# A change to a kernel

A Trainium2 kernel in raw Bass. Each change is traced through the code before it is run; then its result is given, and at the end why.

## The inputs

From the reference program:

~~~python
kernel_name = 'mk_recurrent_d4_jaxref_r8_e2b9bb'
~~~

The reference program's inputs, by name, type and shape:

~~~text
L0_attn_x: float32 [8, 256, 128]
L0_attn_qk_w: float32 [128, 256]
L0_attn_qk_b: float32 [256]
L0_attn_lepe_w: float32 [3, 128, 128]
L0_attn_lepe_b: float32 [128]
L0_ffn_in_proj_w: float32 [384, 128]
L0_ffn_in_proj_b: float32 [384]
L0_ffn_out_w: float32 [128, 128]
L0_ffn_out_b: float32 [128]
L0_ffn_ln1_g: float32 [128]
L0_ffn_ln1_b: float32 [128]
L0_ffn_router_w: float32 [8, 128]
L0_ffn_router_b: float32 [8]
L0_ffn_w1: float32 [8, 128, 128]
L0_ffn_b1: float32 [8, 128]
L0_ffn_w2: float32 [8, 128, 128]
L0_ffn_b2: float32 [8, 128]
L0_ffn_ln2_g: float32 [128]
L0_ffn_ln2_b: float32 [128]
L1_attn_ln_scale: float32 [128]
L1_attn_ln_bias: float32 [128]
L1_attn_W_hidden: float32 [128, 512]
L1_attn_b_hidden: float32 [512]
L1_attn_W_qk: float32 [128, 128]
L1_attn_b_qk: float32 [128]
L1_attn_os_weight: float32 [2, 128]
L1_attn_os_bias: float32 [2, 128]
L1_attn_W_out: float32 [256, 128]
L1_attn_b_out: float32 [128]
L1_ffn_Wr: float32 [128, 8]
L1_ffn_br: float32 [8]
L1_ffn_W1: float32 [8, 128, 512]
L1_ffn_b1: float32 [8, 512]
L1_ffn_W2: float32 [8, 512, 128]
L1_ffn_b2: float32 [8, 128]
L1_ffn_gamma: float32 [128]
L1_ffn_beta: float32 [128]
L1_ffn_token_mask: int32 [4, 256]
L2_attn_Wq: float32 [128, 128]
L2_attn_bq: float32 [128]
L2_attn_Wk: float32 [128, 128]
L2_attn_bk: float32 [128]
L2_attn_Wv: float32 [128, 128]
L2_attn_bv: float32 [128]
L2_ffn_wf: float32 [128, 128]
L2_ffn_uf: float32 [128, 128]
L2_ffn_bf: float32 [128]
L2_ffn_wi: float32 [128, 128]
L2_ffn_ui: float32 [128, 128]
L2_ffn_bi: float32 [128]
L2_ffn_wc: float32 [128, 128]
L2_ffn_uc: float32 [128, 128]
L2_ffn_bc: float32 [128]
L2_ffn_wo: float32 [128, 128]
L2_ffn_uo: float32 [128, 128]
L2_ffn_bo: float32 [128]
L2_ffn_in_c: float32 [128]
L3_attn_Wr: float32 [128, 2]
L3_attn_br: float32 [2]
L3_attn_step_bias: float32 [3]
L3_attn_ln1_g: float32 [128]
L3_attn_ln1_b: float32 [128]
L3_attn_ln2_g: float32 [128]
L3_attn_ln2_b: float32 [128]
L3_attn_ls1: float32 [128]
L3_attn_ls2: float32 [128]
L3_attn_Wqkv: float32 [128, 384]
L3_attn_Wout: float32 [128, 128]
L3_attn_Wgate: float32 [128, 128]
L3_attn_Win_ssm: float32 [128, 256]
L3_attn_conv_w: float32 [128, 1, 4]
L3_attn_conv_b: float32 [128]
L3_attn_Wout_ssm: float32 [128, 128]
L3_attn_Wg: float32 [128, 8]
L3_attn_W1: float32 [8, 128, 256]
L3_attn_W2: float32 [8, 256, 128]
L3_attn_W3: float32 [8, 128, 256]
L3_ffn_norm_scale: float32 [128]
L3_ffn_gate_w: float32 [128, 8]
L3_ffn_gate_b: float32 [8]
L3_ffn_mlp1_w: float32 [8, 128, 512]
L3_ffn_mlp1_b: float32 [8, 512]
L3_ffn_mlp2_w: float32 [8, 256, 128]
L3_ffn_mlp2_b: float32 [8, 128]
~~~

## The kernel

This version passes the check below. Parts that the changes do not touch are left out, as marked.

~~~python
import numpy as np
import concourse.bass as bass
from concourse import mybir
from concourse.alu_op_type import AluOpType as ALU
F32 = mybir.dt.float32
BF16 = mybir.dt.bfloat16
I32 = mybir.dt.int32
ACT = mybir.ActivationFunctionType
AX = mybir.AxisListType.X
P = 128
C = 128
NB, NS = 8, 256
NT = NB * NS // P
TOK = NB * NS
E = 8
# ... lines 16 to 18 left out
TILES = 40
# ... lines 20 to 24 left out
    def up(self):
        self.total[0] += 1
        return self.sem, self.step
    def at(self, k):
        return self.sem, (self.base + k + 1) * self.step
    def now(self):
        return self.sem, self.total[0] * self.step
# ... lines 32 to 43 left out
def take(lane, steps=1):
    for _ in range(steps):
        next(lane, None)
# ... lines 47 to 50 left out
def grow(ap, n):
    return ap.unsqueeze(1).broadcast_to((ap.shape[0], n, ap.shape[1]))
def grow_in(ap, n):
    return ap.unsqueeze(2).broadcast_to((ap.shape[0], ap.shape[1], n))
class Pack:
    def __init__(self, fields):
        self.at, n = {}, 0
# ... lines 58 to 63 left out
        return self
    def __getitem__(self, name):
        a, b = self.at[name]
# ... lines 67 to 73 stand in the diff
R0 = [("lepe_b", 128), ("out_b", 128), ("ln1_g", 128), ("ln1_b", 128),
      ("router_b", 8), ("b2", 1024)]
W1 = [("hidden", 512), ("qk", 128), ("out", 256), ("router", 8), ("ln_g", 1), ("ln_b", 1), ("qk_b", 1),
# ... lines 77 to 130 left out
        self.t1_ids = sb("t1", [P, NT, C + 2])
        self.t1 = self.t1_ids[:, :, 0:C]
# ... lines 133 to 147 left out
        self.k8 = [sb(f"byexpert{i}", [P, NT, E]) for i in range(8)]
# ... lines 149 to 155 left out
        self.digits = sb("digits", [P, 8], I32)
# ... lines 157 to 171 left out
        self.rows = dt("rows", (TOK, C), F32, kind="Internal").ap()
        self.parts = [dt(f"{n}_parts", (3 * 8, NB, 16 * NS), BF16, kind="Internal").ap() for n in "qk"]
        self.D, self.A, self.G = self.sig("dve_step"), self.sig("act_step"), self.sig("pool_step")
    def sbuf(self, name, shape, dt=F32):
        return self.nc.alloc_sbuf_tensor(name, shape, dt)
    def sig(self, name, step=1):
        name = self.same.get(name, name)
        if name not in self.signals:
            self.signals[name] = ([0], self.nc.alloc_semaphore(f'{len(self.signals)}_{name}'))
        return Mark(*self.signals[name], step)
    def bank(self, i, n=512):
        return self.banks[:, i * 512:i * 512 + n]
# ... lines 184 to 195 left out
        self.D, self.A, self.G = n.D, n.A, n.G
# ... lines 197 to 222 left out
class Start(Stage):
# ... lines 224 to 229 left out
    def load(self, name, pack, rows=False):
        dst, src = pack.tensor[:, pack.start:pack.start + pack.width], self.n.ins[name]
        self.sync.dma_start(dst, src.broadcast_to((P, pack.width)) if rows else src).then_inc(*self.n.w_in[name].up())
    def sp(self):
# ... lines 234 to 241 left out
        clear = lambda i, tiles: sp.dma_start((n.ys if i == 1 else n.xs)[i].rearrange("(t p) c -> p t c", p=P),
                                              grow(n.zero[:, 0:C + (1, 0, 2, 1)[i]], tiles)).then_inc(*n.cleared[i].up())
# ... lines 244 to 287 left out
class Norm(Stage):
# ... lines 289 to 294 left out
        self.factors, self.rows_d, self.rows_a = n.sig("norm_factors"), n.sig("norm_rows_d"), n.sig("norm_rows_a")
# ... lines 296 to 301 left out
    def tile(self, t):
        for s in self.source(t):
            self.vector.wait_ge(*s)
    def dve(self):
        n, v, D, st = self.n, self.vector, self.D, self.n.stats
# ... lines 307 to 312 left out
        v.tensor_tensor(diff, st[:, :, 1], st[:, :, 4], ALU.subtract).then_inc(*D.up())
# ... lines 314 to 323 left out
        v.scalar_tensor_tensor(out=nmr, in0=both, scalar=-0.5, in1=rstd, op0=ALU.mult, op1=ALU.mult).then_inc(*self.factors.up())
# ... lines 325 to 327 left out
        v.wait_ge(*self.factors.at(0))
        for t in range(NT):
            if t % 3 != 2:
                v.tensor_scalar(self.dst[:, t, :], self.src[:, t, :], rstd[:, t:t + 1], nmr[:, t:t + 1], ALU.mult,
                                ALU.add).then_inc(*self.rows_d.up())
                yield
        if self.gain is not None:
            d = self.dst[:, 0:11, :]
            v.wait_ge(*self.rows_d.at(10))
            v.wait_ge(*self.rows_a.at(4))
            v.tensor_tensor(d, d, grow(self.gain, 11), ALU.mult).then_inc(*D.up())
            v.wait_ge(*D.now())
            v.tensor_tensor(d, d, grow(self.bias, 11), ALU.add).then_inc(*self.gained_d.up())
        yield
    def act(self):
# ... lines 343 to 348 left out
        a.wait_ge(*self.factors.at(0))
        for t in range(2, NT, 3):
            a.activation(self.dst[:, t, :], self.src[:, t, :], ACT.Identity, bias=nmr[:, t:t + 1],
                         scale=rstd[:, t:t + 1]).then_inc(*self.rows_a.up())
            yield
    def pool(self):
        if self.gain is not None:
            g, G, d = self.gpsimd, self.G, self.dst[:, 11:NT, :]
            g.wait_ge(*self.rows_d.at(10))
            g.wait_ge(*self.rows_a.at(4))
            g.tensor_tensor(d, d, grow(self.gain, NT - 11), ALU.mult).then_inc(*G.up())
            g.wait_ge(*G.now())
            g.tensor_tensor(d, d, grow(self.bias, NT - 11), ALU.add).then_inc(*self.gained_p.up())
        yield
class Norms(Stage):
# ... lines 364 to 366 left out
    def setup(self):
        n = self.n
        self.factors, self.rows_d, self.rows_a = n.sig("norm_factors"), n.sig("norm_rows_d"), n.sig("norm_rows_a")
        self.variance, self.root = n.sig("norm_variance"), n.sig("norm_root")
        flat = [n.k8[i][:, 0:4, :].rearrange("p t e -> p (t e)") for i in (5, 6)]
# ... lines 372 to 383 left out
    def on_dve(self, dst, which, t):
        rstd, nmr = self.factor(which, t)
        self.vector.tensor_scalar(dst[:, t, :], self.n.x[:, t, :], rstd, nmr, ALU.mult, ALU.add).then_inc(*self.rows_d.up())
    def on_act(self, dst, which, t):
        rstd, nmr = self.factor(which, t)
        self.scalar.activation(dst[:, t, :], self.n.x[:, t, :], ACT.Identity, bias=nmr, scale=rstd).then_inc(*self.rows_a.up())
    def late(self, t):
        self.on_act(self.n.xn, 0, t)
    def dve(self):
        n, v, D, st = self.n, self.vector, self.D, self.n.stats
# ... lines 394 to 401 left out
        v.tensor_tensor(diff, st[:, :, 1], st[:, :, 4], ALU.subtract).then_inc(*D.up())
# ... lines 403 to 414 left out
        v.scalar_tensor_tensor(out=f[:, 2:4, :], in0=grow(both, 2), scalar=-0.5, in1=f[:, 0:2, :], op0=ALU.mult,
                               op1=ALU.mult).then_inc(*self.factors.up())
        yield
        v.wait_ge(*self.factors.at(0))
# ... lines 419 to 424 left out
    def act(self):
        act_root(self.n, self.rstd, self.var, self.variance.at(0), self.root)
        yield
        self.scalar.wait_ge(*self.factors.at(0))
# ... lines 429 to 432 left out
class Turn(Stage):
# ... lines 434 to 444 left out
        return self.out_a.at([p for p in range(4) if p not in self.by_dve].index(q))
    def pe(self):
# ... lines 447 to 449 left out
        for q in range(4):
            ps = n.bank(self.use_banks[q])
# ... lines 452 to 459 left out
    def shaped(self, q):
        d, ps = self.dst(q), self.n.bank(self.use_banks[q])
        return d, ps if len(d.shape) == 2 else ps.rearrange("p (b n) -> p b n", n=NS)
    def dve(self):
        v = self.vector
        for q in self.by_dve:
            d, ps = self.shaped(q)
# ... lines 467 to 469 left out
            v.tensor_copy(d, ps).then_inc(*self.out_d.up())
            yield
    def act(self):
        a = self.scalar
        for q in (p for p in range(4) if p not in self.by_dve):
            d, ps = self.shaped(q)
# ... lines 476 to 478 left out
            if self.gain is None:
                a.activation(d, ps, ACT.Copy).then_inc(*self.out_a.up())
            else:
                a.activation(d, ps, ACT.Identity, bias=self.bias, scale=self.gain).then_inc(*self.out_a.up())
# ... lines 483 to 507 left out
class Router(Stage):
# ... lines 509 to 511 left out
        self.lg_mm, self.lg, self.top, self.asked, self.summed, self.placed, self.tiles, self.t_exp = (
            n.sig(f"route_{s}") for s in ("logits_mm", "logits", "top", "asked", "summed", "placed", "tiles", "exp"))
# ... lines 514 to 529 left out
        n, v, D = self.n, self.vector, self.D
# ... lines 531 to 552 left out
        n, v, D, t = self.n, self.vector, self.D, self.n.v[9][:, :]
# ... lines 554 to 566 left out
    def pe_prefix(self, k, marks, bank):
        pe, ps = self.tensor, self.n.bank(bank)
        flat = marks[:, :, :].rearrange("p t e -> p (t e)")
# ... lines 570 to 572 left out
    def dve_prefix(self, k, out, bank):
        n, v, D, ps = self.n, self.vector, self.D, self.n.bank(bank)
        tot = n.k8[5][:, :, :].rearrange("p t e -> p (t e)")
        incl = n.k8[7][:, :, :].rearrange("p t e -> p (t e)")
# ... lines 577 to 580 left out
        v.tensor_tensor_scan(incl, self.c["scan_mask"], tot, 0.0, ALU.mult, ALU.add).then_inc(*D.up())
# ... lines 582 to 587 left out
        v, D, u = self.vector, self.D, self.n.k8[3][:, :, :]
# ... lines 589 to 592 left out
    def dve_slots(self, ohs, route, bank, pause=0):
        n, v, D = self.n, self.vector, self.D
# ... lines 595 to 603 left out
        n, v, D = self.n, self.vector, self.D
        idx, gates, expert_of = n.routes[route]
        at = n.k8[6][:, :, :]
# ... lines 607 to 615 left out
        v.tensor_tensor_scan(end, self.c["ones"][:, 0:E], rounded, 0.0, ALU.mult, ALU.add).then_inc(*D.up())
# ... lines 617 to 628 left out
                        self.c["tile_start"][0:1, :].unsqueeze(2).broadcast_to((1, TILES, E)), ALU.is_le).then_inc(*D.up())
# ... lines 630 to 636 left out
    def __init__(self, n, name, rows, table, route, fan, sources, limit=None, second=None, ids=None, pace=None, gates=None):
        self.ids, self.pace, self.gates = ids, pace, gates
        self.rows, self.table, self.route, self.fan, self.sources, self.limit = rows, table, route, fan, sources, limit
# ... lines 640 to 654 left out
                g.tensor_copy(self.ids, self.c["row_id"]).then_inc(*self.G.up())
# ... lines 656 to 728 left out
        n, v, D = self.n, self.vector, self.D
# ... lines 730 to 739 left out
class GeluExperts(Stage):
    F, NF, TILES, RETURNS = 128, 1, 23, 16
# ... lines 742 to 753 left out
        cut = lambda first, k: [n.work[:, first + 128 * i:first + 128 * i + 128] for i in range(k)]
        self.rows = [n.work[:, (C + 1) * i:(C + 1) * (i + 1)] for i in range(4)]
        self.hT, self.wb, self.aT, self.yb = (cut(516 + 512 * i, k) for i, k in enumerate((4, 4, 4, self.RETURNS)))
    def returned(self, g):
        every = len(self.row_out)
        return self.row_out[g % every].at(4 * (g // every) + (3 if 4 * g + 4 <= self.TILES else 2))
# ... lines 760 to 778 left out
        pe, N, bank, tb, yb = self.tensor, self.TILES, self.n.bank, self.turn_banks, self.y_banks
# ... lines 780 to 864 left out
class FullExperts(Stage):
# ... lines 866 to 869 left out
    def setup(self):
# ... lines 871 to 875 left out
        w, flat = n.work, [a[:, :, :].rearrange("p t c -> p (t c)") for a in (n.g, n.t1_ids)]
        self.rows = [flat[k // NT][:, k % NT * 128:k % NT * 128 + 128] for k in range(20)]
# ... lines 878 to 887 left out
        at = 0
# ... lines 889 to 986 left out
class HeadsAttention(Stage):
    PROJ = (("k", 0), ("k", 1), ("q", 0), ("k", 2), ("k", 3), ("q", 1), ("q", 2), ("q", 3))
    def setup(self):
# ... lines 990 to 998 left out
        t1, g = (a[:, :, :].rearrange("p t c -> p (t c)") for a in (n.t1_ids, n.g))
# ... lines 1000 to 1006 left out
    def made(self, k):
        before = sum(self.pooled(i) for i in range(k))
# ... lines 1009 to 1020 left out
    def pe(self):
        n, pe, c, wq, bank = self.n, self.tensor, self.c, self.n.w0["qkv"], self.n.bank
# ... lines 1023 to 1035 left out
        for k in range(32):
            prod = self.prods[k % 6]
            pe.wait_ge(*self.made(k))
            if k < 16:
                t, sg = k // 2, k % 2
                for half in range(2):
                    ps = bank(2 + 2 * (t // 4) + half)[:, t % 4 * 128:t % 4 * 128 + 128]
# ... lines 1043 to 1067 left out
        n, v, D = self.n, self.vector, self.D
# ... lines 1069 to 1139 left out
        at = [3600]
# ... lines 1141 to 1154 left out
        n, pe, bank = self.n, self.tensor, self.n.bank
# ... lines 1156 to 1208 left out
        n, v, D, c = self.n, self.vector, self.D, self.c
# ... lines 1210 to 1307 left out
        n, v, D = self.n, self.vector, self.D
        heads = lambda a: a.rearrange("p (r h e) -> p r h e", r=4, e=16)
        rows = lambda a: a.rearrange("p (r c) -> p r c", c=C)
# ... lines 1311 to 1361 left out
        n, v, D = self.n, self.vector, self.D
# ... lines 1363 to 1380 left out
        n, v, D = self.n, self.vector, self.D
# ... lines 1382 to 1391 left out
    def tile(self, t):
        n, v, D, four = self.n, self.vector, self.D, slice(t, t + 4)
        if t % 4 == 0:
            for s in self.source(t):
                v.wait_ge(*s)
            v.tensor_tensor(n.t1[:, four, :], n.t1[:, four, :], n.g[:, four, :], ALU.add).then_inc(*D.up())
            v.wait_ge(*D.now())
# ... lines 1399 to 1421 left out
    rows = LinearRows(n, features, conv)
# ... lines 1423 to 1542 left out
class RowMap(Stage):
    TILES = TOK * 5 // 4 // P
# ... lines 1545 to 1547 left out
    def setup(self):
        n, T = self.n, 2 * NT
        self.tiles, self.rows, self.slots, self.mm, self.made = (n.sig(f"map_{s}") for s in ("tiles", "rows", "slots", "mm", "made"))
        flat, t1 = n.work[:, 6656:8704], n.t1_ids[:, :, :].rearrange("p t c -> p (t c)")
# ... lines 1552 to 1554 left out
        self.both, self.flat = both, t1[:, 384:384 + T * self.TILES].bitcast(BF16)
# ... lines 1556 to 1576 left out
        n, v, D, T, N = self.n, self.vector, self.D, 2 * NT, self.TILES
# ... lines 1578 to 1667 left out
        n, v, D, c, CAP = self.n, self.vector, self.D, self.c, self.CAP
# ... lines 1669 to 1684 left out
        v.tensor_copy(n.digits[:, :], c["digits"]).then_inc(*D.up())
# ... lines 1686 to 1779 left out
    def tile(self, t):
        n, v, D, q = self.n, self.vector, self.D, slice(t, t + 4)
        if t % 4:
            return
        for s in self.source(t):
            v.wait_ge(*s)
        if t < 12:
            for k in range(t, t + 4):
                v.scalar_tensor_tensor(out=n.t1[:, k, :], in0=n.t1[:, k, :], scalar=self.gate(0, k), in1=n.xn[:, k, :], op0=ALU.mult,
                                       op1=ALU.add).then_inc(*D.up())
        else:
            v.wait_ge(*self.first.at(3))
            v.tensor_tensor(n.t1[:, q, :], n.t1[:, q, :], n.xn[:, q, :], ALU.add).then_inc(*D.up())
        v.wait_ge(*self.second.at(t + 3))
        v.wait_ge(*D.now())
        v.tensor_tensor(n.t1[:, q, :], n.t1[:, q, :], n.g[:, q, :], ALU.add).then_inc(*D.up())
        v.wait_ge(*D.now())
# ... lines 1797 to 1885 left out
        n, v, D, st = self.n, self.vector, self.D, self.st
# ... lines 1887 to 1929 left out
class RotaryWeights(Stage):
    def setup(self):
        self.mm, self.n.rotated = self.n.sig("rotary_weights_mm"), self.n.sig("rotary_weights")
    def pe(self):
        n, pe, w2, ps = self.n, self.tensor, self.n.w2, self.n.bank(7)
# ... lines 1935 to 2022 left out
        n, v, D = self.n, self.vector, self.D
# ... lines 2024 to 2066 left out
    recurrence.after = [before.done(0), before.done(NT - 1)]
# ... lines 2068 to 2073 left out
    fill.after = [recurrence.done(NT - 1)]
    n.run(fill)
    return recurrence
class HeadSpace(Stage):
# ... lines 2078 to 2121 left out
    def pe_pass1(self, s, bank):
        n, pe, b, h = self.n, self.tensor, s // 16, s % 16
        q, k, ps = self.qs[b % 2], self.ks[b % 2], n.bank(bank)
# ... lines 2125 to 2139 left out
    def pe_maxima(self, b, half, bank=5):
# ... lines 2141 to 2147 left out
    def dve_maxima(self, b, half, bank=5):
        v, D, mp, m = self.vector, self.D, self.mparts[half], self.n.bank(bank)[0:16, 0:128]
# ... lines 2150 to 2154 left out
        v.tensor_tensor(self.resid, m, mp[:, 0, :], ALU.subtract).then_inc(*D.up())
# ... lines 2156 to 2158 left out
        v.tensor_tensor(mp[:, 2, :], self.resid, mp[:, 1, :], ALU.subtract).then_inc(*self.mp.up())
# ... lines 2160 to 2166 left out
class HeadParts(Stage):
# ... lines 2168 to 2214 left out
    def act_values(self, j):
        n, a = self.n, self.scalar
        a.wait_ge(*self.v_mm.at(j))
        a.activation(n.t1[:, 4 * j:4 * j + 4, :], n.bank(4 + j % 2).rearrange("p (r c) -> p r c", c=C), ACT.Copy).then_inc(*self.values.up())
    def dve(self):
        n, v = self.n, self.vector
        for k in range(10):
            u = k - 1
            if 0 <= u < 8:
# ... lines 2224 to 2226 left out
                v.tensor_tensor(self.rs[u % 2], n.bank(4 + u % 2), self.three[u % 3][:, 0, :], ALU.subtract).then_inc(*self.rest.up())
            u = k - 2
            if u >= 0:
# ... lines 2230 to 2232 left out
                v.tensor_tensor(q3[:, 2, :], self.rs[u % 2], q3[:, 1, :], ALU.subtract).then_inc(*self.low.up())
# ... lines 2234 to 2249 left out
class HeadFill(Stage):
    def sp(self):
# ... lines 2252 to 2255 left out
        first, rows = heads.FILLED, P - heads.FILLED
        for dst, src in ((heads.ks, n.bf16_ones), (heads.qs, n.zero[:, 0:128])):
            for d in dst:
                sp.dma_start(d[first:P, :].bitcast(F32).rearrange("p (k n) -> p k n", n=128),
                             grow(src[first:P, :], 16)).then_inc(*heads.filled.up())
        for V in heads.Vs:
            sp.dma_start(V.rearrange("p r h x -> p (r h x)").rearrange("p (k n) -> p k n", n=128), grow(n.zero[:, 0:128], 8)).then_inc(
# ... lines 2263 to 2313 left out
class Gates3(Stage):
    def setup(self):
# ... lines 2316 to 2322 left out
        flat = n.xn[:, :, :].rearrange("p t c -> p (t c)")
        self.sgb, self.zb, self.xcb = (flat[:, 512 * i:512 * i + 512] for i in (1, 2, 3))
    def pe(self):
        n, pe, w3, bank = self.n, self.tensor, self.n.w3, self.n.bank
# ... lines 2327 to 2362 left out
        rows = lambda x: x.rearrange("p (r c) -> p r c", c=C)
# ... lines 2364 to 2390 left out
    def dve(self):
        n, v, D, w3, r3 = self.n, self.vector, self.D, self.n.w3, self.n.r3
# ... lines 2393 to 2395 left out
        v.tensor_tensor(self.hl, n.bank(3, NT * 2).rearrange("p (t n) -> p t n", n=2), grow(r3["halt_b"], NT), ALU.add).then_inc(*self.lg.up())
        yield
        yield
        for j in range(4):
# ... lines 2400 to 2406 left out
            if j == 2:
# ... lines 2408 to 2412 left out
                v.tensor_tensor(rem, rem, h, ALU.subtract).then_inc(*D.up())
# ... lines 2414 to 2420 left out
            v.scalar_tensor_tensor(out=self.xcb, in0=n.bank(1), scalar=w3["conv_b"], in1=self.sgb, op0=ALU.add,
                                   op1=ALU.mult).then_inc(*self.gated.up())
            v.wait_ge(*self.gated.at(j))
# ... lines 2424 to 2428 left out
class RouteFfn(Router):
# ... lines 2430 to 2444 left out
    def act(self):
# ... lines 2446 to 2450 left out
        a.wait_ge(*self.top.at(0))
# ... lines 2452 to 2454 left out
    def dve(self):
        n, v, D, r3 = self.n, self.vector, self.D, self.n.r3
# ... lines 2457 to 2462 left out
        v.tensor_tensor(n.v[8][:, :], n.v[7][:, :], n.v[6][:, :], ALU.subtract).then_inc(*self.top.up())
        yield from self.dve_slots([n.k8[1], n.k8[2]], 1, 0, 2)
class HeadsSoftmax(Stage):
# ... lines 2466 to 2469 left out
    def pe(self):
        n, pe, h, bank, w3 = self.n, self.tensor, self.h, self.n.bank, self.n.w3
        for s in self.free:
            pe.wait_ge(*s)
        for s in range(128 + 9):
# ... lines 2475 to 2477 left out
            if s < 128:
                q, k, ps = h.qs[b % 2], h.ks[b % 2], bank(2 + s % 3)
# ... lines 2480 to 2523 left out
            if m >= 0 and m % 16 == 15:
                pe.wait_ge(*h.otT.at(m // 16))
# ... lines 2526 to 2534 stand in the diff
            if s == 124:
                self.mix.pe_prefix(0)
            self.experts.beside_pe(s)
            yield
    def dve(self):
        n, v, h, bank = self.n, self.vector, self.h, self.n.bank
# ... lines 2541 to 2543 left out
        mix = self.mix
        factors, choose, gates, place = mix.dve_factors(0), mix.dve_choose(0), mix.dve_gates(0), mix.dve_place_group(0)
        for s in range(128 + 9):
# ... lines 2547 to 2566 left out
            if m >= 0 and m % 16 == 15:
                mb = m // 16
                v.wait_ge(*h.vals.at(mb))
                v.wait_ge(*h.out_mm.at(mb))
# ... lines 2571 to 2587 stand in the diff
    def act(self):
        n, a, h, bank = self.n, self.scalar, self.h, self.n.bank
        for s in self.free:
# ... lines 2591 to 2593 left out
        for s in range(128 + 9):
            if s < 128:
# ... lines 2596 to 2598 left out
                a.activation(h.PT[s % 8], bank(2 + s % 3), ACT.Exp, scale=float(np.float32(8.0) ** np.float32(-0.5))).then_inc(*h.exp.up())
# ... lines 2600 to 2607 left out
            if m >= 0 and m % 16 == 15:
                if m // 16:
                    a.wait_ge(*h.out_mm.at(m // 16 - 1))
                a.wait_ge(*h.ot_t.at(m // 16))
# ... lines 2612 to 2621 stand in the diff
    def pool(self):
        n, g, G, h = self.n, self.gpsimd, self.G, self.h
        for s in self.free:
            g.wait_ge(*s)
        g.wait_ge(*G.now())
        send, blend = self.sent.pool(), self.blend
        def some(k):
            for _ in range(k):
                next(send, None)
        def values(b):
            if b >= 2:
                g.wait_ge(*h.pv.at(4 * (b - 2) + 3))
            g.tensor_copy(h.Vs[b % 2][:, :, :, 0:8], n.t1[:, 2 * b:2 * b + 2, :].rearrange("p r (h x) -> p r h x", h=16)).then_inc(*h.vals.up())
# ... lines 2635 to 2648 stand in the diff
        for s in self.free:
            sp.wait_ge(*s)
        for s in range(128):
# ... lines 2652 to 2661 left out
class Blend(Stage):
# ... lines 2663 to 2665 left out
    def setup(self):
        n = self.n
        self.based, self.gated, self.made, self.made_d = (n.sig(f"blend_{s}") for s in ("based", "gated", "made", "d"))
# ... lines 2669 to 2674 left out
    def rows(self, b):
        n, g, two, steps = self.n, self.gpsimd, slice(2 * b, 2 * b + 2), self.gated
        t_, s_ = n.t1[:, two, :], n.s[:, two, :]
        g.wait_ge(*n.heads.out.at(b))
        g.tensor_tensor(t_, t_, n.g[:, two, :], ALU.mult).then_inc(*steps.up())
        g.wait_ge(*steps.now())
        g.tensor_tensor(t_, t_, grow_in(n.alpha[:, two], C), ALU.mult).then_inc(*steps.up())
        g.wait_ge(*steps.now())
        g.wait_ge(*self.based.at(b))
        g.tensor_tensor(s_, s_, t_, ALU.add).then_inc(*self.made.up())
    def early(self, t):
        n, v = self.n, self.vector
        v.wait_ge(*self.done(t))
        v.bn_stats(n.stats[:, t, :], n.s[:, t, :]).then_inc(*self.D.up())
    def dve(self):
        n, v, two = self.n, self.vector, slice(14, 16)
        v.wait_ge(*n.heads.out.at(7))
        v.tensor_tensor(n.t1[:, two, :], n.t1[:, two, :], n.g[:, two, :], ALU.mult).then_inc(*self.D.up())
        v.wait_ge(*self.D.now())
        v.wait_ge(*self.based.at(7))
        for t in (14, 15):
            v.scalar_tensor_tensor(out=n.s[:, t, :], in0=n.t1[:, t, :], scalar=n.alpha[:, t:t + 1], in1=n.s[:, t, :], op0=ALU.mult,
                                   op1=ALU.add).then_inc(*self.made_d.up())
        yield
class MixRoute(Router):
    GROUPS, ROOM, PACE = ((0, 8), (8, 16)), 2048, 4
    def __init__(self, n, blend):
        self.blend = blend
        super().__init__(n)
    def setup(self):
        super().setup()
        n = self.n
# ... lines 2707 to 2719 stand in the diff
        n, pe, bank = self.n, self.tensor, (1, r)[g]
        for s in free:
            pe.wait_ge(*s)
        for k in range(4):
            t = 8 * g + 4 * r + k
            pe.wait_ge(*self.row(t))
            ins = pe.transpose(n.bank(bank)[:, k * 128:(k + 1) * 128], n.t1[:, t, :], self.c["ident"])
        ins.then_inc(*self.turned.up())
    def act_rows(self, g):
        n, a = self.n, self.scalar
        a.wait_ge(*self.factors.at(g))
        for t in range(*self.GROUPS[g]):
            if t % 3 == 2:
                a.activation(n.t1[:, t, :], n.s[:, t, :], ACT.Identity, bias=n.v[5][:, t:t + 1],
                             scale=n.v[4][:, t:t + 1]).then_inc(*self.rows_a.up())
    def act_turned(self, g, r):
        n, a, first = self.n, self.scalar, 8 * g + 4 * r
        a.wait_ge(*self.turned.at(2 * g + r))
        a.activation(n.g[:, first:first + 4, :], n.bank((1, r)[g]).rearrange("p (t c) -> p t c", c=C), ACT.Identity,
                     bias=n.w3["ln2_b"], scale=n.w3["ln2_g"]).then_inc(*self.copied.up())
# ... lines 2740 to 2743 left out
            for k in range(4 * r, 4 * r + 4):
                ins = pe.matmul(n.bank(1 - g)[:, k * E:(k + 1) * E], n.g[:, 8 * g + k, :], w, start=True, stop=True)
        ins.then_inc(*self.lg_mm.up())
# ... lines 2747 to 2752 stand in the diff
        ins.then_inc(*self.summed.up())
    def act_exps(self, g):
        n, a, T = self.n, self.scalar, self.group(g)
        lg, p2 = n.k8[0][:, T, :], n.v[1][:, T]
# ... lines 2757 to 2760 left out
    def dve_factors(self, g):
        n, v, D, T = self.n, self.vector, self.D, self.group(g)
# ... lines 2763 to 2765 left out
        v.tensor_tensor(diff, st[:, :, 1], st[:, :, 4], ALU.subtract).then_inc(*D.up())
# ... lines 2767 to 2793 left out
            v.scalar_tensor_tensor(out=y, in0=t, scalar=1.5, in1=y, op0=ALU.add, op1=ALU.mult).then_inc(*D.up())
            yield
# ... lines 2796 to 2801 stand in the diff
                v.tensor_scalar(n.t1[:, t, :], n.s[:, t, :], n.v[4][:, t:t + 1], n.v[5][:, t:t + 1], ALU.mult,
                                ALU.add).then_inc(*self.rows_d.up())
                yield
    def dve_first(self):
        v, D = self.vector, self.D
        v.tensor_scalar(self.bases[0], self.c["iota8"], float(self.ROOM), None, ALU.mult).then_inc(*D.up())
        for m in self.marks:
            v.tensor_scalar(m[:, 8, :], self.c["iota8"], 0.0, None, ALU.mult).then_inc(*D.up())
    def dve_choose(self, g):
        n, v, D, T = self.n, self.vector, self.D, self.group(g)
        lg, first, second, u, l2 = (n.k8[i][:, T, :] for i in (0, 1, 2, 3, 4))
        top, next_, low, p2 = (n.v[i][:, T] for i in (6, 7, 8, 1))
        io = grow(self.c["iota8"], 8)
# ... lines 2815 to 2817 left out
        for cur, m, oh in ((lg, top, first), (l2, next_, second)):
# ... lines 2819 to 2837 left out
        v.tensor_tensor(self.marks[g][:, 0:8, :], first, second, ALU.add).then_inc(*self.asked.up())
        yield
        v.tensor_tensor(lg, lg, grow_in(top, E), ALU.subtract).then_inc(*self.less.up())
        yield
        v.tensor_tensor(p2, next_, top, ALU.subtract).then_inc(*self.p2.up())
        yield
    def dve_gates(self, g):
        n, v, D, T = self.n, self.vector, self.D, self.group(g)
        lg, gates = n.k8[0][:, T, :], n.routes[0][1]
# ... lines 2847 to 2863 left out
        v.tensor_tensor(gates[:, 0, T], Z, sm, ALU.mult).then_inc(*self.gated.up())
        v.tensor_tensor(gates[:, 1, T], p2, sm, ALU.mult).then_inc(*self.gated.up())
        yield
    def dve_place_group(self, g):
        n, v, D, T = self.n, self.vector, self.D, self.group(g)
# ... lines 2869 to 2876 stand in the diff
            v.tensor_tensor(u, n.k8[1 + i][:, T, :], at, ALU.mult).then_inc(*D.up())
            v.wait_ge(*D.now())
            v.tensor_reduce(out, u, AX, ALU.add).then_inc(*D.up())
# ... lines 2880 to 2882 left out
    def dve_tiles(self):
        n, v, D = self.n, self.vector, self.D
        first, rounded, end, past = (n.e8[i][:, :] for i in range(4))
        expert_of, tf = n.routes[0][2], n.tile_f[:, :, :]
        v.tensor_tensor(end, end, first, ALU.subtract).then_inc(*D.up())
# ... lines 2888 to 2895 left out
        v.tensor_tensor_scan(end, self.c["ones"][:, 0:E], rounded, 0.0, ALU.mult, ALU.add).then_inc(*D.up())
        v.tensor_scalar(past, rounded, -1.0, float(self.ROOM), ALU.mult, ALU.add).then_inc(*D.up())
        v.wait_ge(*D.now())
        v.tensor_tensor(tf, end[0:1, :].unsqueeze(1).broadcast_to((1, TILES, E)),
                        self.c["tile_start"][0:1, :].unsqueeze(2).broadcast_to((1, TILES, E)), ALU.is_le).then_inc(*D.up())
# ... lines 2901 to 2911 left out
        v.tensor_tensor(n.row_of[:, :], n.tile_n[:, :], self.c["tile_start"][0:1, :], ALU.add).then_inc(*self.tiles.up())
        yield
    def pool_group(self, g):
        n, p, T = self.n, self.gpsimd, self.group(g)
# ... lines 2916 to 2918 left out
        p.wait_ge(*self.gated.at(2 * g + 1))
        p.wait_ge(*self.placed.at(2 * g + 1))
        for j in range(2):
# ... lines 2922 to 2926 left out
            else:
                p.tensor_copy(ids, self.c["row_id"][:, T]).then_inc(*self.G.up())
            p.wait_ge(*self.G.now())
            for k, t in enumerate(range(*self.GROUPS[g])):
                if k % self.PACE == 0 and k:
                    p.wait_ge(*self.sent.at(16 * g + 8 * j + k - 1))
                p.indirect_dma_start(n.xs[2][:, :], bass.IndirectOffsetOnAxis(ap=idx[:, j, t:t + 1], axis=0),
# ... lines 2934 to 2940 stand in the diff
        self.begin, self.route, self.mix, self.after = begin, route, mix, after
        super().__init__(n)
    def setup(self):
        n, wk = self.n, self.n.work
        self.row_in = [n.sig(f"expert_in{u}", 16) for u in range(8)]
        self.row_out = [n.sig(f"expert_back{u}", 16) for u in range(self.RETURNS // 4)]
# ... lines 2947 to 2951 left out
        cut = lambda first, w, k=4: [wk[:, first + w * i:first + w * i + w] for i in range(k)]
        self.rows, self.hT, self.ha, self.hm, self.at_, self.yb = (
            cut(*x) for x in ((0, C + 2, 8), (1040, C), (1552, 512), (4096, 512), (6144, 256, 3), (6912, C, self.RETURNS)))
        self.at_ += cut(3600, 256, 1)
    def ffn(self, t):
        return t < self.FFN
# ... lines 2958 to 2969 left out
    def returned(self, g):
        every = len(self.row_out)
        return self.row_out[g % every].at(2 * (g // every) + 1)
# ... lines 2973 to 2978 left out
    def sp(self):
# ... lines 2980 to 2982 left out
        def rows(t):
            if t < self.TILES:
                if t == self.FFN:
                    sp.wait_ge(*self.mix.sent_done())
                    sp.wait_ge(*self.mix.tiles.at(1))
                if t >= 8:
                    sp.wait_ge(*self.turned.at(t - 8))
                    sp.wait_ge(*self.told(t - 8))
                if self.ffn(t):
                    src = n.xs[3][t * P:(t + 1) * P, :]
                else:
                    k = t - self.FFN
                    src = n.xs[2][bass.ds(sp.value_load(n.row_of[0:1, k:k + 1], min_val=0, max_val=134 * P), P), :]
                sp.dma_start(self.rows[t % 8][:, 0:src.shape[1]], src).then_inc(*self.row_in[t % 8].up())
# ... lines 2997 to 3002 left out
    def pe_turn(self, t):
# ... lines 3004 to 3011 left out
        if t == self.ALONE:
            pe.wait_ge(*self.mix.placed.at(3))
        pe.wait_ge(*self.row_in[t % 8].at(t // 8))
        pe.transpose(self.turn_bank(t), self.rows[t % 8][:, 0:C], self.c["ident"]).then_inc(*self.turned.up())
    def pe_load(self, t):
# ... lines 3017 to 3021 left out
        if t == self.FFN:
            pe.wait_ge(*self.mix.tiles.at(0))
# ... lines 3024 to 3068 left out
    def act_turned(self, t):
        n, a, w3 = self.n, self.scalar, self.n.w3
        if t < self.TILES:
            gain, bias = (w3["norm"], 0.0) if self.ffn(t) else (w3["ln2_g"], w3["ln2_b"])
            a.wait_ge(*self.prod1.at(t - 4))
            a.wait_ge(*self.turned.at(t))
            a.activation(self.hT[t % 4], self.turn_bank(t), ACT.Identity, scale=gain, bias=bias).then_inc(*self.xT.up())
# ... lines 3076 to 3140 left out
    def dve_y(self, m):
        n, v = self.n, self.vector
        if m % 2 == 0 and m >= self.RETURNS:
            v.wait_ge(*self.returned((m - self.RETURNS) // 2))
# ... lines 3145 to 3148 left out
        else:
            k = m - self.FFN
            v.wait_ge(*self.told(m))
            v.tensor_scalar(self.yb[m % self.RETURNS], self.y_bank(m), n.gate_of[:, k:k + 1], None, ALU.mult).then_inc(*self.y.up())
# ... lines 3153 to 3170 left out
    def pool(self):
        g, n = self.gpsimd, self.n
        for _ in self.mix.pool_group(1):
            pass
        for t in range(self.TILES):
            if t % 2 == 0 and t >= 2 * len(self.row_out):
                g.wait_ge(*self.returned(t // 2 - len(self.row_out)))
            ys = n.ys[3] if self.ffn(t) else n.ys[2]
            g.wait_ge(*self.told(t))
# ... lines 3180 to 3185 stand in the diff
        self.blend, self.mix, self.experts = blend, mix, experts
        super().__init__(n)
    def begin(self, eng):
        for s in self.experts.after:
            eng.wait_ge(*s)
    def pe(self):
        e, m = self.experts, self.mix
# ... lines 3193 to 3281 left out
class FfnGate(Stage):
    def __init__(self, n, rows, got, sent, idle, pause):
        self.rows, self.got, self.sent, self.idle, self.pause = rows, got, sent, idle, pause
# ... lines 3285 to 3291 left out
    def early(self, t):
        n, v = self.n, self.vector
        v.scalar_tensor_tensor(out=n.s[:, t, :], in0=n.s[:, t, :], scalar=n.wsum[:, t:t + 1], in1=n.xn[:, t, :], op0=ALU.mult,
                               op1=ALU.add).then_inc(*self.early_made.up())
        if t == 0:
            v.wait_ge(*self.sent)
        v.tensor_scalar(n.t1[:, t, :], n.r3["ls2"], n.wsum[:, t:t + 1], None, ALU.mult).then_inc(*self.early_made.up())
# ... lines 3299 to 3306 left out
    def quarter(self, q, k):
# ... lines 3308 to 3316 left out
        else:
            v.wait_ge(*self.early_made.at(2 * (4 * q + 3) + 1))
            v.tensor_tensor(a(n.g), a(n.g), a(n.t1), ALU.mult).then_inc(*self.D.up())
# ... lines 3320 to 3347 left out
        self.rows, self.got = rows, got
# ... lines 3349 to 3354 left out
        n, v, D = self.n, self.vector, self.D
# ... lines 3356 to 3373 left out
def layer3(n, before):
# ... lines 3375 to 3386 left out
    blend = Blend(n, norms)
    mix = MixRoute(n, blend)
    softmax.blend, softmax.mix = blend, mix
# ... lines 3390 to 3398 left out
    rows = [n.work[:, i * 2048:(i + 1) * 2048].rearrange("p (t c) -> p t c", c=C) for i in range(2)]
# ... lines 3400 to 3402 left out
def build(nc, ins, out):
    n = Net(nc, ins, out.rearrange("(t p) c -> p t c", p=P))
    before = layer0(n)
    before = layer1(n, before)
    n.run(Load3(n))
    before = layer2(n, before)
    layer3(n, before)
def constants():
    f = np.float32
    i = np.arange(P)
    t = {"ident": np.eye(P), "ones": np.ones((P, P)), "before": (i[:, None] < i[None, :]),
         "swap": (i[:, None] == (i[None, :] + 64) % P)}
    channel = np.where(i < 64, 2 * i, 2 * (i - 64) + 1)
    t["heads"] = (channel[:, None] // 16 == np.arange(8)[None, :]) / f(NS)
    t["kv_mask"] = (i[:, None] // 16 == i[None, :] // 16) / np.sqrt(f(NS))
    n = np.arange(NS, dtype=f)
    theta = f(1.0) / f(10000.0) ** (np.arange(64, dtype=f) / f(64))
    ang = (n[:, None] * theta).T
    t["rope_cos"] = np.concatenate([np.cos(ang)] * 2)
    t["rope_sin"] = np.concatenate([-np.sin(ang), np.sin(ang)])
    rot = np.eye(P)
    rot[2 * np.arange(64) + 1, 2 * np.arange(64)] = -1
    rot[2 * np.arange(64), 2 * np.arange(64) + 1] = 1
    t["rot2"] = rot
    inv = f(10000.0) ** (np.arange(0, 64, 2, dtype=f) / f(64))
    rad = n[:, None] / inv
    t["rope2"] = np.repeat(np.stack((np.sin(rad), np.cos(rad)), axis=-1).reshape(NS, -1), 2, axis=-1).T
    t["iota8"] = np.tile(np.arange(8), (P, 1))
# ... lines 3431 to 3436 stand in the diff
    t["digit_sum"] = (i[:, None] // 16 == i[None, :] // 16) & (i[:, None] % 16 > 0)
    t["digit_first"] = i[:, None] == 16 * np.arange(8)[None, :]
    t["iota128"] = np.tile(i, (P, 1))
    t["row_id"] = i[:, None] + P * np.arange(NT)[None, :]
    return t
def packed(fields, values):
    return np.ascontiguousarray(np.concatenate([np.asarray(values[n], np.float32).reshape(-1, w) for n, w in fields], axis=1))
def lay_out(a):
    T = np.transpose
    even_first = np.r_[0:C:2, 1:C:2]
    o = {"x": a["L0_attn_x"].reshape(TOK, C), "consts": packed(CONSTS, constants())}
    g = lambda p: (lambda n: np.asarray(a[p + n]))
    A, B = g("L0_attn_"), g("L0_ffn_")
    o["w0"] = packed(W0, {
# ... lines 3451 to 3454 left out
        "head_at": np.arange(P)[:, None, None] // 8 * 8 + np.arange(8)[None, :, None] == np.arange(P)[None, None, :],
# ... lines 3456 to 3500 left out
~~~

## The check

Each version is built for the chip and then run in the instruction-level simulator with its race detector on. The run must end, and the outputs must be finite and agree with the reference within bounds. A version can fail by a data race, a semaphore race, a deadlock, NaN or inf, wrong values, a read of memory that it has not written, or a refusal by the build. The simulator fills memory that was never written with NaN and refuses most reads of bytes that still belong to an earlier tile. The race detector takes semaphore waits and drains, with what follows from them, as order. Queue order serves between TensorE's matmuls and transposes, except in the row-tile case below; on another engine it does not order a compute instruction's write after an earlier compute instruction's read, whatever the distance. It also counts as data races, when nothing orders them, two engines on one PSUM bank and 32-partition quadrant, reads included; two matmuls from different row tiles of one tiling mode into one bank and quadrant; and two Pool instructions in which different Q7 cores both read or both write the same 16 partitions, the cores being counted from each operand's start partition. A wait on an engine's compute instruction covers its earlier compute instructions. Most reads of SBUF or PSUM bytes last written under another tensor's name are refused, padding included.

## Change 1, to the kernel above

~~~diff
--- before.py
+++ after.py
@@ -67,7 +67,7 @@
         return self.tensor[:, self.start + a:self.start + b]
 CONSTS = [("ident", 128), ("ones", 128), ("before", 128), ("swap", 128), ("heads", 8), ("kv_mask", 128),
           ("rope_cos", 256), ("rope_sin", 256), ("rot2", 128), ("rope2", 256), ("iota8", 8), ("iota320", 8),
-          ("tile_start", 40), ("scan_mask", 128), ("digits", 8), ("digit_sum", 128), ("digit_first", 8), ("row_id", 16), ("iota128", 128)]
+          ("tile_start", 40), ("scan_mask", 128), ("scan_mask8", 64), ("digits", 8), ("digit_sum", 128), ("digit_first", 8), ("row_id", 16), ("iota128", 128)]
 W0 = [("q", 128), ("k", 128), ("lepe", 384), ("qkv", 384), ("out", 128), ("router", 8), ("q_b", 1), ("k_b", 1),
       ("mq_b", 1), ("mk_b", 1), ("mv_b", 1), ("ln1_g", 1), ("ln1_b", 1), ("ln2_g", 1), ("ln2_b", 1), ("b1", 8), ("head_at", 1024),
       ("w1", 1024), ("w2", 1024)]
@@ -2526,9 +2526,9 @@
                 for r in range(2):
                     ins = pe.matmul(bank(5)[:, r * 128:(r + 1) * 128], h.otTb[:, r * 128:(r + 1) * 128], w3["attn_out"], start=True, stop=True)
                 ins.then_inc(*h.out_mm.up())
-            if s == 114:
+            if s == 113:
                 self.mix.pe_turn(0, 0, [h.mx.at(127)])
-            if s == 117:
+            if s == 116:
                 self.mix.pe_turn(0, 1, [self.mix.copied.at(0)])
             if s == 119:
                 self.mix.pe_logits(0)
@@ -2571,17 +2571,15 @@
                 v.tensor_copy(n.t1[:, 2 * mb:2 * mb + 2, :], bank(5, 256).rearrange("p (r c) -> p r c", r=2)).then_inc(*h.out.up())
             if s == 16:
                 self.mix.dve_first()
-            if s >= 41 and (s - 41) % 16 in (0, 2) and s < 128:
-                self.blend.early((s - 41) // 16 * 2 + (s - 41) % 16 // 2)
-            if s in (132, 134):
-                self.blend.early((s - 108) // 2)
-            if s >= 92:
-                take(factors, 1 if s < 108 else 2)
+            if s >= 30 and (s - 30) % 16 in (0, 2):
+                self.blend.early((s - 30) // 16 * 2 + (s - 30) % 16 // 2)
+            if s >= 82:
+                take(factors)
             if s >= 120:
                 take(choose, 5)
-            if s >= 124:
+            if s >= 125:
                 take(gates, 2)
-            if s >= 126:
+            if s >= 127:
                 take(place, 3)
             self.experts.beside_dve(s)
             yield
@@ -2612,10 +2610,8 @@
                 a.activation(h.otTb, bank(5, 256), ACT.Copy).then_inc(*h.otT.up())
             if s % 8 == 4 and s < 128:
                 self.norms.late(s // 8)
-            if s == 112:
-                self.mix.act_rows(0)
-            if s in (115, 118):
-                self.mix.act_turned(0, (s - 115) // 3)
+            if s in (114, 117):
+                self.mix.act_turned(0, (s - 114) // 3)
             if s == 123:
                 self.mix.act_exps(0)
             yield
@@ -2635,14 +2631,15 @@
         values(0)
         values(1)
         for w in range(8):
-            some(1)
-            if w >= 2:
-                blend.rows(w - 2)
-            some(4)
+            some(3)
+            if w >= 1:
+                blend.rows(w - 1)
+            some(2)
             blend.base(w)
             if w < 6:
                 values(w + 2)
-        blend.rows(6)
+            if w == 6:
+                self.mix.pool_rows(0)
         yield from self.mix.pool_group(0)
     def sp(self):
         h, sp = self.h, self.sync
@@ -2707,13 +2704,20 @@
         self.less, self.p2, self.exps = (n.sig(f"route3_{s}") for s in ("less", "p2", "exps"))
         self.factors, self.rows_d, self.rows_a = n.sig("norm_factors"), n.sig("norm_gained_d"), self.t_exp
         self.turned, self.copied, self.sent = n.sig("turned"), n.sig("turned_out_a"), n.sig("sent_2", 16)
-        self.gated = self.top
+        self.gated, self.rows_p = self.top, n.sig("norm_gained_p")
         self.marks = [a[:, 0:9, :] for a in (n.chosen, n.tie)]
         self.bases = [n.e8[i][:, :] for i in range(3)]
     def group(self, g):
         return slice(*self.GROUPS[g])
     def row(self, t):
-        return self.rows_a.at(t // 3) if t % 3 == 2 else self.rows_d.at(t - t // 3)
+        if t < 8:
+            return self.rows_p.at(t)
+        return self.rows_a.at((t - 8) // 3) if t % 3 == 2 else self.rows_d.at(t - 8 - (t - 7) // 3)
+    def pool_rows(self, g):
+        n, p = self.n, self.gpsimd
+        p.wait_ge(*self.factors.at(g))
+        for t in range(*self.GROUPS[g]):
+            p.tensor_scalar(n.t1[:, t, :], n.s[:, t, :], n.v[4][:, t:t + 1], n.v[5][:, t:t + 1], ALU.mult, ALU.add).then_inc(*self.rows_p.up())
     def sent_done(self):
         return self.sent.at(2 * NT - 1)
     def pe_turn(self, g, r, free):
@@ -2747,6 +2751,11 @@
     def pe_prefix(self, g):
         pe, ps, marks = self.tensor, self.n.bank(1, 9 * E).rearrange("p (t e) -> p t e", e=E), self.marks[g]
         pe.wait_ge(*self.asked.at(g))
+        if g == 0:
+            flat = marks[:, 0:8, :].rearrange("p t e -> p (t e)")
+            pe.matmul(self.n.bank(1)[:, 0:64], self.c["before"], flat, start=True, stop=True)
+            pe.matmul(self.n.bank(1)[:, 64:128], self.c["ones"], flat, start=True, stop=True).then_inc(*self.summed.up())
+            return
         pe.matmul(ps, self.c["before"], marks, start=True, stop=False)
         for k in range(8):
             ins = pe.matmul(ps[:, k + 1:9, :], self.c["ones"], grow(marks[:, k, :], 8 - k), start=False, stop=(k == 7))
@@ -2796,6 +2805,8 @@
         v.wait_ge(*D.now())
         v.scalar_tensor_tensor(out=nmr, in0=both, scalar=-0.5, in1=y, op0=ALU.mult, op1=ALU.mult).then_inc(*self.factors.up())
         yield
+        if g == 0:
+            return
         v.wait_ge(*self.factors.at(g))
         for t in range(*self.GROUPS[g]):
             if t % 3 != 2:
@@ -2869,8 +2880,21 @@
         at, u, out, idx = n.k8[6][:, T, :], n.k8[3][:, T, :], n.v[9][:, T], n.routes[0][0]
         ps = n.bank(1, 9 * E).rearrange("p (t e) -> p t e", e=E)
         v.wait_ge(*self.summed.at(g))
-        v.tensor_tensor(at, ps[:, 0:8, :], grow(self.bases[g], 8), ALU.add).then_inc(*D.up())
-        v.tensor_tensor(self.bases[g + 1], ps[:, 8, :], self.bases[g], ALU.add).then_inc(*D.up())
+        if g == 0:
+            tot, incl = (n.k8[i][:, T, :].rearrange("p t e -> p (t e)") for i in (5, 7))
+            v.tensor_copy(tot.rearrange("p (e t) -> p e t", t=8),
+                          n.bank(1)[:, 64:128].rearrange("p (t e) -> p e t", e=E)).then_inc(*D.up())
+            v.tensor_tensor(at, n.bank(1)[:, 0:64].rearrange("p (t e) -> p t e", e=E), grow(self.bases[0], 8), ALU.add).then_inc(*D.up())
+            v.wait_ge(*D.now())
+            v.tensor_tensor_scan(incl, self.c["scan_mask8"], tot, 0.0, ALU.mult, ALU.add).then_inc(*D.up())
+            v.wait_ge(*D.now())
+            v.tensor_tensor(tot, incl, tot, ALU.subtract).then_inc(*D.up())
+            v.tensor_tensor(self.bases[1], incl.rearrange("p (e t) -> p e t", t=8)[:, :, 7], self.bases[0], ALU.add).then_inc(*D.up())
+            v.wait_ge(*D.now())
+            v.tensor_tensor(at, at, tot.rearrange("p (e t) -> p t e", t=8), ALU.add).then_inc(*D.up())
+        else:
+            v.tensor_tensor(at, ps[:, 0:8, :], grow(self.bases[g], 8), ALU.add).then_inc(*D.up())
+            v.tensor_tensor(self.bases[g + 1], ps[:, 8, :], self.bases[g], ALU.add).then_inc(*D.up())
         yield
         for i in range(2):
             v.wait_ge(*D.now())
@@ -2934,7 +2958,7 @@
                                      n.t1_ids[:, t, :], None).then_inc(*self.sent.up())
                 yield
 class LastExperts(Stage):
-    FFN, TILES, RETURNS, AHEAD = 39, 78, 28, 3
+    FFN, TILES, RETURNS, AHEAD, SPACED = 39, 78, 28, 3, 16
     EARLY, LOOP, ALONE = 4, 8, 11
     ALPHA = 1.702
     def __init__(self, n, begin, route, mix, after):
@@ -3180,6 +3204,9 @@
             g.wait_ge(*self.y.at(t))
             g.indirect_dma_start(ys[:, :], bass.IndirectOffsetOnAxis(ap=n.back_to[:, t:t + 1], axis=0), self.yb[t % self.RETURNS], None,
                                  bounds_check=ys.shape[0] - 1, oob_is_err=False).then_inc(*self.row_out[t // 2 % len(self.row_out)].up())
+            if t < self.SPACED and t % 4 == 3:
+                g.wait_ge(*self.returned(t // 2 - 1))
+                g.wait_ge(*self.returned(t // 2))
             yield
 class Opening(Stage):
     def __init__(self, n, blend, mix, experts):
@@ -3431,6 +3458,7 @@
     t["iota320"] = np.tile(np.arange(8) * 320, (P, 1))
     t["tile_start"] = np.tile(np.arange(TILES) * P, (P, 1))
     t["scan_mask"] = np.tile(i % NT != 0, (P, 1))
+    t["scan_mask8"] = np.tile(i[0:64] % 8 != 0, (P, 1))
     digit = i[:, None] % 16 * 16.0 ** np.arange(7, -1, -1)[None, :]
     digit[i % 16 >= 4, 0] = 0x7F000000
     t["digits"] = digit
~~~

### Trace

1. Hunks in order.
- CONSTS gains `("scan_mask8", 64)`: 256 more bytes per partition.
- HeadsSoftmax.pe: `pe_turn(0, 0)` moves from s=114 to 113, `pe_turn(0, 1)` from 117 to 116.
- HeadsSoftmax.dve: `early`, `factors`, `gates` and `place` get new steps.
- HeadsSoftmax.act: `act_rows(0)` is removed, and `act_turned(0, r)` moves to 114 and 117.
- HeadsSoftmax.pool: `blend.rows` runs one trip earlier, and `pool_rows(0)` is added at w=6.
- MixRoute: new mark `rows_p` on `norm_gained_p`, new `row(t)`, new `pool_rows`.
- `pe_prefix(0)`: two matmuls into bank 1, columns 0–63 and 64–127.
- `dve_factors(0)` returns after the factors.
- `dve_place_group(0)`: scan over k8[5] and k8[7], rows T.
- LastExperts: `SPACED` = 16, with extra Pool waits on `returned`.
- constants(): the values of `scan_mask8`.

2. Constant. `np.tile(i[0:64] % 8 != 0, (P, 1))` is [128, 64]; `packed` reshapes to (-1, 64), so 128 rows. The name and width match CONSTS.

3. Early rows. `(s - 30) % 16 in (0, 2)` gives t=0 at 30, t=1 at 32, t=6 at 78, t=7 at 80, t=12 at 126 and t=13 at 128; 142 is past the last s=136. All of 0..13 are covered once, as before. Factors start at 82, after t=7 at 80, so the stats rows of group 0 have been issued.

4. Pool order. Does moving `rows(w - 1)` earlier close a cycle? Trip w=1 runs `rows(0)`, after `values(2)` and `base(0)` of trip 0. Trip 7 runs `rows(6)` after `base(6)`. `rows(w-1)` waits on `n.heads.out.at(w-1)`, for which the vector side waits on `h.vals.at(w-1)`; values up to w+1 are already issued by then. No cycle appears there. The removed trailing `blend.rows(6)` is now the w=7 trip.

5. `pool_rows(0)`. It waits on `self.factors.at(0)`, then reads n.s rows 0..7 and writes n.t1 rows 0..7. Are the Pool's own earlier writes of n.s ordered? `early(t)` waits on `self.done(t)` before `bn_stats`, and the factors follow the stats, so the factors' wait carries the blend's last step, its reads of t1 included. The scalars are [P,1] SBUF operands and no PSUM is touched. The Trainium skill warns that consecutive Pool instructions are not a barrier between cores; here each core stays on its own partitions, and the wait orders the rest.

6. Factors on time? Turn (0,0) sits at PE step 113 and needs `rows_p`, hence factors(0). The number of yields inside `dve_factors` is partly left out. The old schedule had taken 24 by the end of step 111, before ACT's wait at 112; the new one reaches 24 takes at step 105. A cycle is not shown by the printed lines.

7. `row(t)` for group 0: `self.rows_p.at(t)`, t=0..7. `pool_rows(0)` increments rows_p eight times in order, so at(0)..at(7) fit.

8. `row(t)` for group 1, ACT rows: tiles with t%3==2 are 8, 11, 14; `(t - 8) // 3` is 0, 1, 2. `act_rows(1)` makes three increments, and `act_rows(0)` is gone, so the base fits.

9. `row(t)` for group 1, DVE rows: `self.rows_d.at(t - 8 - (t - 7) // 3)`. `dve_factors(1)` runs `for t in range(*self.GROUPS[g])` with `if t % 3 != 2`: tiles 9, 10, 12, 13, 15, five increments, indices 0..4. `dve_factors(0)` now returns before its loop and adds none. The formula gives:
- t=9: 1 − 0 = 1, where 0 is the tile's own index.
- t=10: 2 − 1 = 1, equal to its own index.
- t=12: 4 − 1 = 3, own index 2.
- t=13: 5 − 2 = 3, equal.
- t=15: 7 − 2 = 5, own index 4.

10. Is `at` zero-based? `return self.sem, (self.base + k + 1) * self.step`: at(5) asks for a sixth increment after the base. The old formula confirms it: t=15 gave 15 − 5 = 10, the eleventh of the eleven tiles with t%3 != 2. Norm's `self.rows_d.at(10)` counts the same eleven. So rows 9 and 12 wait for one increment too many, harmlessly, while row 15 waits for an increment that the five tiles never supply.

11. Could something else supply it? rows_d is `n.sig("norm_gained_d")`, a shared name, but the old indices matched the eleven in-stage increments exactly, so no foreign increment fell among them. A later user would come after the final experts, which depend on this routing. `pe_turn(1, 1)` has t = 8 + 4 + k for k=0..3, so k=3 executes `pe.wait_ge(*self.row(15))` on the tensor queue. The call for g=1 lies in left-out lines of Opening, but `act_turned` with bank `(1, r)[g]`, `placed.at(3)` and `pool_group(1)` show that group 1 is processed. `turned.at(3)` then never comes, so neither do the group-1 logits, slots or sends, and `sent_done()` stalls the last experts' loads too.

12. `pe_prefix(0)`: both matmuls start and stop alone on disjoint columns of bank 1. The second increments `summed`, and a wait on it covers the first. `marks[:, 0:8, :]` is contiguous, so its flattening holds 64 columns. Closed.

13. `dve_place_group(0)`: tot is the per-tile sums in (e t) order, and the mask resets every 8 columns. `incl - tot` is the exclusive prefix; the last inclusive entry plus base 0 gives `bases[1]`. Each dependent step has `v.wait_ge(*D.now())`; `at` is written before the second such wait and read after it. The following loop begins with another wait.

14. Spaced sends: at t=3, `returned(0)` and `returned(1)` are the second increments of row_out[0] and row_out[1], issued for t=1 and t=3. At t=15 they are `returned(6)` and `returned(7)`, with 14 semaphores. All those sends are issued already, so the waits are met.

15. Weighing. The arithmetic of group 0 holds on the printed lines, and no unordered access was found. The certain fault is the index for tile 15: the tensor queue waits for a sixth rows_d increment when only five are made, on every schedule. The forecast is a hang at `pe_turn(1, 1)`. The remaining doubt is an unseen increment of `norm_gained_d`.

Verdict before the run: it deadlocks (chance of passing: 4 in 100).

### Result

The version deadlocked.

~~~text
DeadlockException: Deadlock detected!
simulate(): machine quiescent with 63 timeline(s) still parked — deadlock:
  core 0 I-13116: parked on SemWait { wait: SyncWait { sync_type: semaphore, id: 150, ant_name: Some("50_route_logits_mm"), wait_mode: sem_ge_imm, wait_value: Some(5), wait_reg: None }, receive_overhead_ns: 7 }
  core 0 I-14868: parked on SemWait { wait: SyncWait { sync_type: semaphore, id: 129, ant_name: Some("29_turned"), wait_mode: sem_ge_imm, wait_value: Some(28), wait_reg: None }, receive_overhead_ns: 8 }
[cut]
~~~

## Trying a fix

Steps 9 to 11 found the fault. "29_turned" at 28 likely is turned.at(3), the increment pe_turn(1, 1) withholds at row(15). "50_route_logits_mm" at 5 likely awaits the logits behind it. Subtracting (t - 5) // 3 gives indices 0, 1, 2, 3, 4.

~~~diff
--- before.py
+++ after.py
@@ -2713,5 +2713,5 @@
         if t < 8:
             return self.rows_p.at(t)
-        return self.rows_a.at((t - 8) // 3) if t % 3 == 2 else self.rows_d.at(t - 8 - (t - 7) // 3)
+        return self.rows_a.at((t - 8) // 3) if t % 3 == 2 else self.rows_d.at(t - 8 - (t - 5) // 3)
     def pool_rows(self, g):
         n, p = self.n, self.gpsimd
~~~

Tiles 9, 10, 12, 13 and 15 now wait for exactly the five increments made by dve_factors(1), so pe_turn(1, 1) can finish. Tiles 8, 11 and 14 keep their correct ACT indices. The patch adds no memory and no instruction. The remaining risk is a race or wrong value behind the deadlock, in the moved Pool rows, the group 0 scan or the left-out parts; the printed lines show none. Chance of passing: 88 in 100.

The patched version passed the check.

The run confirms that the index was the fault and that the rest of the change passes with it; the patched version was not run on a chip. The patch cures it: rows 9, 10, 12, 13 and 15 each wait for their own increment, and nothing of the change is given up. The link from the message to `turned.at(3)` and the group-1 logits rests on left-out lines, as "likely" says.

## Why change 1 failed

The code decides the case: by `(self.base + k + 1) * self.step`, index 5 asks for a sixth increment, and five cannot meet it. Before the change `dve_factors(0)` supplied the increments of tiles 0, 1, 3, 4, 6 and 7, and `t - t // 3` counted them in. A chip would be harmed too: the Trainium skill's page on debugging hangs lists unsatisfiable semaphore waits among the usual causes.

The trace in hindsight. The forecast before the run was right. Steps 9 and 10 decided it, and their recount holds.

Step 14 is false in "with 14 semaphores": `self.RETURNS // 4` with RETURNS = 28 gives 7, so `returned(7)` is the fourth increment of row_out[0], supplied by t=15. Its conclusion stands.

Step 4 is false in "values up to w+1" for w=7: the last call is `values(7)`.

Step 5 rested on `done`, step 6 on yields, and steps 11 and 15 on the group-1 call in Opening, all left out. The deadlock, together with the one-line repair that passed, settles the doubt about an unseen `norm_gained_d` increment. The patched version, which keeps the code of steps 6 and 14, shows no hang there.

To carry over. When a change moves some tiles off a shared semaphore, list the increments that remain and evaluate the rewritten index for every waiting tile, the last one above all, against that count.
